# A change to a kernel

A Trainium2 kernel in raw Bass. Each change is traced through the code before it is run; then its result is given, and at the end why.

## The inputs

The reference program's inputs, by name, type and shape:

~~~text
L0_attn_x: float32 [32, 256, 128]
L0_attn_Wkqv: float32 [16, 128, 264]
L0_attn_bkqv: float32 [16, 264]
L0_attn_Wp: float32 [128, 128]
L0_attn_bp: float32 [128]
L0_ffn_gate_w: float32 [16, 128]
L0_ffn_e_bias: float32 [16]
L0_ffn_gate_proj: float32 [16, 64, 128]
L0_ffn_up_proj: float32 [16, 64, 128]
L0_ffn_down_proj: float32 [16, 128, 64]
L0_ffn_shared_gate_w: float32 [64, 128]
L0_ffn_shared_up_w: float32 [64, 128]
L0_ffn_shared_down_w: float32 [128, 64]
L1_attn_wq: float32 [128, 128]
L1_attn_wk: float32 [128, 128]
L1_attn_wv: float32 [128, 128]
L1_attn_wo: float32 [128, 128]
L1_ffn_w1: float32 [128, 512]
L1_ffn_b1: float32 [512]
L1_ffn_w2: float32 [512, 128]
L1_ffn_b2: float32 [128]
~~~

## The kernel

This version passes the check below. Parts that the changes do not touch are left out, as marked.

~~~python
from contextlib import ExitStack
import concourse.bass as bass
from concourse import mybir
ALU = mybir.AluOpType
ACT = mybir.ActivationFunctionType
F32 = mybir.dt.float32
BF16 = mybir.dt.bfloat16
F32R = mybir.dt.float32r
AX_X = mybir.AxisListType.X
P = 128
H = 16
DH = P // H
# ... lines 13 to 16 left out
E = 16
INTER = 64
NG = 4
# ... lines 20 to 22 left out
SCALING = 2.5
PAIRS = E // 2
BLOCKS = PAIRS + 1
CHUNK = 512
# ... lines 27 to 37 stand in the diff
    if isinstance(count, int) and count <= 0:
        return
    engine.wait_ge(semaphore, count)
def pe_split_product(nc, out, hi, lo, other_hi, other_lo, stop):
    nc.tensor.matmul(out, hi, other_hi, start=True, stop=False)
    nc.tensor.matmul(out, hi, other_lo, start=False, stop=False)
    return nc.tensor.matmul(out, lo, other_hi, start=False, stop=stop)
class Names:
    def __init__(self, nc, stack):
        self.nc, self.stack = nc, stack
    def sb(self, name, shape, dt=F32):
        return self.stack.enter_context(self.nc.sbuf_tensor(name, shape, dt))
    def ps(self, name, shape, dt=F32):
        return self.stack.enter_context(self.nc.psum_tensor(name, shape, dt))
    def sem(self, name):
        return self.stack.enter_context(self.nc.semaphore(name))
# ... lines 54 to 69 stand in the diff
        wqT = m.sb("wqT", [P, H, P])
        wkT = m.sb("wkT", [P, H, P])
        exact = m.sb("exact", [P, 2, 512])
# ... lines 73 to 86 stand in the diff
        DVE_COPY, ACT_COPY, ROUND, FOLD = range(4)
        def job(kind, parts, cols, items, dst):
            jobs.append((kind, parts, cols, items, dst))
        def transposes(kind, sources, dst, parts=P):
            items = [(slice(P * i, P * i + s.shape[0]), s, None) for i, s in enumerate(sources)]
            cols = P * len(sources) if sources[0].shape[0] == P else sources[0].shape[0]
            job(kind, parts, cols, items, dst)
# ... lines 94 to 110 left out
        transposes(DVE_COPY, [b1_rows[:, :]], keep.b1T[:, :])
        gates = len(jobs)
# ... lines 113 to 120 stand in the diff
        transposes(DVE_COPY, [down_cols[:, E, :]], keep.downT[0:INTER, PAIRS, :], parts=INTER)
        late = len(jobs)
# ... lines 123 to 125 left out
        by_act = lambda n: sum(1 for one in jobs[0:n + 1] if one[0] in (ACT_COPY, FOLD))
        with nc.Block() as block:
# ... lines 128 to 134 stand in the diff
                for dst, src in (
                    (bq_rows[:, :], io["L0_attn_bkqv"][:, P:2 * P]),
# ... lines 137 to 141 left out
                    (b1_rows[:, :], io["L1_ffn_b1"].rearrange("(w p) -> w p", p=P)),
                ):
# ... lines 144 to 157 stand in the diff
                    (router_rows[:, :], io["L0_ffn_gate_w"]),
                    (qkvo_rows[:, 0, :], io["L1_attn_wq"]),
                    (qkvo_rows[:, 1, :], io["L1_attn_wk"]),
                    (qkvo_rows[:, 2, :], io["L1_attn_wv"]),
                    (qkvo_rows[:, 3, :], io["L1_attn_wo"]),
# ... lines 163 to 182 stand in the diff
                    nc.gpsimd.tensor_scalar(flat(keep.fold_hi), exact[:, g % 2, :], 1.0, 0.0, ALU.mult, ALU.add
                                            ).then_inc(rounded, 1)
                    pool.wait_ge(rounded, g + 1)
                    nc.gpsimd.tensor_tensor(flat(keep.fold_lo), exact[:, g % 2, :], flat(keep.fold_hi), ALU.subtract
                                            ).then_inc(split, 1)
            @block.tensor
            def _(pe):
                pe.wait_ge(ident_in, 16)
                pe.wait_ge(consts_in, 16)
                for n, (kind, parts, cols, items, dst) in enumerate(jobs):
                    i = n % 8
                    if n == 0:
                        pe.wait_ge(small_in, 16 * 6)
# ... lines 196 to 205 stand in the diff
                    elif n == late:
                        pe.wait_ge(late_in, 16 * 6)
# ... lines 208 to 213 left out
                    for at, (c, lhsT, rhs) in enumerate(items):
                        if rhs is None:
                            rows = lhsT.shape[0]
# ... lines 217 to 223 left out
            def _(act):
# ... lines 225 to 228 left out
                for n, (kind, parts, cols, items, dst) in enumerate(jobs):
# ... lines 230 to 234 left out
                    if kind == ROUND:
                        src = src.rearrange("p (a b) -> p a b", a=dst[0].shape[1])
                        nc.scalar.copy(dst[0], src).then_inc(hi_done, 1)
# ... lines 238 to 242 left out
                    else:
                        src = src.rearrange("p (a b) -> p a b", a=dst.shape[1])
                        nc.scalar.copy(dst, src).then_inc(read_by_act, 1)
                act.wait_ge(var_done, tiles)
                act.wait_ge(eps_set, 1)
                nc.scalar.activation(std[:, :], keep.mv[:, :, 1], ACT.Sqrt, bias=eps[:, 0:1]).then_inc(std_done, 1)
            @block.vector
            def _(dve):
                v = nc.vector
                def stats(some):
                    for t in some:
                        if t % (4 * TB) == 0:
                            dve.wait_ge(x_in[t // (4 * TB)], 16)
                        v.bn_stats(keep.stats[:, t, :], keep.x[:, t, :]).then_inc(stats_done, 1)
                def aggregates(some):
                    dve.wait_ge(stats_done, some[-1] + 1)
                    for t in some:
                        v.bn_aggr(keep.mv[:, t, :], keep.stats[:, t, :]).then_inc(var_done, 1)
                dve.wait_ge(consts_in, 16)
# ... lines 262 to 264 left out
                for n, (kind, parts, cols, items, dst) in enumerate(jobs):
# ... lines 266 to 276 left out
                    if kind == ROUND:
                        hi, lo = dst
# ... lines 279 to 282 left out
                    else:
                        if len(dst.shape) == 3:
                            src = src.rearrange("p (a b) -> p a b", a=dst.shape[1])
# ... lines 286 to 293 stand in the diff
                v.scalar_tensor_tensor(out=keep.shift[:, :], in0=keep.mv[:, :, 0], scalar=-1.0,
                                       in1=keep.rstd[:, :], op0=ALU.mult, op1=ALU.mult)
def rstd_of_all(nc, keep, tiles, name):
    with ExitStack() as stack:
        m = Names(nc, stack)
        std, eps = m.sb(f"std_{name}", [P, tiles]), m.sb(f"eps_{name}", [P, 1])
        eps_set, std_done = m.sem(f"eps_set_{name}"), m.sem(f"std_done_{name}")
        inverted = m.sem(f"inverted_{name}")
        with nc.Block() as block:
            @block.scalar
            def _(act):
                act.wait_ge(eps_set, 1)
                nc.scalar.activation(std[:, :], keep.mv[:, :, 1], ACT.Sqrt, bias=eps[:, 0:1]).then_inc(std_done, 1)
            @block.vector
            def _(dve):
                nc.vector.memset(eps[:, :], LN_EPS).then_inc(eps_set, 1)
                dve.wait_ge(std_done, 1)
                nc.vector.reciprocal(keep.rstd[:, :], std[:, :]).then_inc(inverted, 1)
                dve.wait_ge(inverted, 1)
                nc.vector.scalar_tensor_tensor(out=keep.shift[:, :], in0=keep.mv[:, :, 0], scalar=-1.0,
                                               in1=keep.rstd[:, :], op0=ALU.mult, op1=ALU.mult)
def causal_attention(nc, keep, batches):
    pairs = batches // 2
# ... lines 317 to 326 left out
    with ExitStack() as stack:
# ... lines 328 to 331 left out
        x_hi = m.sb("x_hi", [P, 2, W2], F32R)
        x_lo = m.sb("x_lo", [P, 2, W2], F32R)
# ... lines 334 to 346 left out
        g_ps = m.ps("g_ps", [P, 512])
# ... lines 348 to 350 left out
        misc = m.ps("misc0", [P, 512])
        set_up, cleared, stats_done = m.sem("set_up"), m.sem("cleared"), m.sem("stats_done1")
        v_cleared, var_done, mv_kept = m.sem("v_cleared0"), m.sem("var_done1"), m.sem("mv_kept1")
        xh_done, xh_turned, xTs_done = m.sem("xh_done"), m.sem("xh_turned"), m.sem("xTs_done")
        x_rounded, x_split, bp_added = m.sem("x_rounded"), m.sem("x_split"), m.sem("bp_added")
        v_ready, v_done = m.sem("v_ready"), m.sem("v_done")
        g_ready, g_taken, g_rounded, g_split = m.sem("g_ready"), m.sem("g_taken"), m.sem("g_rounded"), m.sem("g_split")
        s_ready, max_done, exp_done = m.sem("s_ready"), m.sem("max_done"), m.sem("exp_done")
        p_turned, pT_done, pT0_done, pv_done = m.sem("p_turned"), m.sem("pT_done"), m.sem("pT0_done"), m.sem("pv_done")
        o_copied, o_turned, rec_done, attn_done = m.sem("o_copied"), m.sem("o_turned"), m.sem("rec_done"), m.sem("attn_done")
        attn_turned, attnT_done, proj_ready, res_done = m.sem("attn_turned"), m.sem("attnT_done"), m.sem("proj_ready"), m.sem("res_done")
# ... lines 362 to 384 left out
        def pe_fold(pe, p, h, i):
# ... lines 386 to 388 left out
            pe_split_product(nc, g_ps[:, :], keep.fold_hi[:, h, :], keep.fold_lo[:, h, :], x_hi[:, i, :],
                             x_lo[:, i, :], True).then_inc(g_ready, 1)
        def pe_scores(pe, p, s, i):
# ... lines 392 to 400 left out
            hi, lo = (part[:, gb, heads_of(s), keys] for part in (g_hi, g_lo))
# ... lines 402 to 548 left out
        def dve_residual(dve, p):
            dve.wait_ge(proj_ready, p + 1)
            dve.wait_ge(bp_added, p + 1)
            xs = keep.x[:, bass.ds(p * PT, PT), :]
            nc.vector.tensor_tensor(xs, misc[:, :].rearrange("p (t d) -> p t d", t=PT), xs, ALU.add
                                    ).then_inc(res_done, 1)
# ... lines 555 to 574 left out
        with nc.Block() as block:
            @block.tensor
            def _(pe):
# ... lines 578 to 615 left out
            def _(act):
# ... lines 617 to 642 left out
            def _(pool):
                nc.gpsimd.memset(xh[:, :, P - 1:P], 1.0).then_inc(set_up, 1)
                nc.gpsimd.memset(ones[:, :], 1.0).then_inc(cleared, 1)
                pool.wait_ge(cleared, 1)
                pool_split_x(pool, 0, 0)
                pool_add_bias(pool, 0)
                for h in range(GH):
                    pool_fold(pool, 0, h)
                def body(p, i, first, last):
                    for s in range(SLOTS):
                        f = fold_in(p, s)
                        if f and not (last and s >= SLOTS - 6):
                            pool_fold(pool, *f)
                        if not last:
                            if s == NORM_AT + 1:
                                pool_add_bias(pool, p + 1)
                            if s == XTURN_AT + 1:
                                pool_split_x(pool, p + 1, 1 - i)
                over_turns(pool, body)
            @block.vector
            def _(dve):
# ... lines 664 to 666 left out
                def body(p, i, first, last):
                    for s in range(SLOTS):
                        if not first and s == PROJECT_AT + 1:
                            dve.wait_ge(res_done, p)
                        if not first and s == PROJECT_AT + 2:
                            dve.wait_ge(stats_done, p * PT)
                        if not first and s == PROJECT_AT + 3:
                            dve.wait_ge(var_done, p * PT)
# ... lines 675 to 701 left out
                dve.wait_ge(res_done, pairs)
                dve_stats(END)
                dve.wait_ge(stats_done, pairs * PT)
                dve_aggregate(END)
                dve.wait_ge(var_done, pairs * PT)
# ... lines 707 to 721 left out
def moe(nc, keep, tiles):
    pairs = tiles // (2 * TC)
# ... lines 724 to 733 stand in the diff
        xTs = m.sb("xTs1", [P, 2, CHUNK])
# ... lines 735 to 741 stand in the diff
        nth = m.sb("nth", [P, T2 * E])
        run = m.sb("run", [P, T2 * E])
        test = m.sb("test", [P, T2, E])
# ... lines 745 to 747 left out
        grank = m.sb("grank", [P, T2, NG])
        gtest = m.sb("gtest", [P, T2, NG])
# ... lines 750 to 782 stand in the diff
                last = nc.tensor.transpose(misc[:, t * P:(t + 1) * P], xh[:, i, t, :], keep.ident)
            last.then_inc(xh_turned, 1)
# ... lines 785 to 790 left out
        def pe_turn_weights(pe, c, i, pair, taken):
            pe.wait_ge(wst_done, pair + 1)
# ... lines 793 to 807 stand in the diff
            after(act, xh_turned, c - 1)
            for t in range(TC):
# ... lines 810 to 812 left out
        def act_xT(act, c, i):
# ... lines 814 to 816 left out
            nc.scalar.copy(xTs[:, i, :], misc[:, :]).then_inc(xTs_done, 1)
# ... lines 818 to 821 left out
        def act_score(act, r):
            act.wait_ge(l_copied, 2 * r + 2)
            after(act, wst_done, r)
# ... lines 825 to 832 stand in the diff
                taken[0] += 1
                ins.then_inc(step, 1)
                dve.wait_ge(step, taken[0])
            v = nc.vector
            def group_ranks(distances):
                for d in distances:
                    lo, hi = slice(0, NG - d), slice(d, NG)
# ... lines 840 to 880 left out
            elif part == 5:
# ... lines 882 to 886 left out
                then(v.tensor_tensor(test[:, :, :], above[:, :, :], score[:, :, :], ALU.mult))
            else:
# ... lines 889 to 904 stand in the diff
        def dve_residual(dve, c):
            dve.wait_ge(down_done, (c + 1) * BLOCKS)
            xs = keep.x[:, bass.ds(c * TC, TC), :]
            nc.vector.tensor_tensor(xs, y_ps[:, :].rearrange("p (t d) -> p t d", t=TC), xs, ALU.add).then_inc(res_done, 1)
        def dve_stats(c):
            for t in range(TC):
                nc.vector.bn_stats(part_stats[:, t, :], keep.x[:, c * TC + t, :]).then_inc(stats_done, 1)
        def dve_aggregate(c):
            for t in range(TC):
                nc.vector.bn_aggr(part_mv[:, t, :], part_stats[:, t, :]).then_inc(var_done, 1)
        def dve_keep_moments(c):
            nc.vector.tensor_copy(keep.mv[:, bass.ds(c * TC, TC), :], part_mv[:, :, :]).then_inc(mv_kept, 1)
        with nc.Block() as block:
            @block.tensor
            def _(pe):
# ... lines 920 to 964 stand in the diff
                act_xT(act, 0, 0)
                act_norm(act, 1, 1)
                act_logits(act, 0, 0)
# ... lines 968 to 980 stand in the diff
                                    act_norm(act, 2 * p + 2 + at, at)
                                if at - 1 in TURN_AT:
# ... lines 983 to 998 stand in the diff
            def _(pool):
                for g in range(NG):
                    nc.gpsimd.memset(level[:, g:g + 1], float(NG - 1 - g)).then_inc(levels_set, 1)
# ... lines 1002 to 1011 stand in the diff
                    dve_route(dve, 0, part)
                def body(p, first, ahead):
                    for i in range(2):
# ... lines 1015 to 1055 stand in the diff
                dve_residual(dve, chunks - 1)
                dve.wait_ge(res_done, chunks)
                dve_stats(chunks - 1)
                dve.wait_ge(stats_done, chunks * TC)
                dve_aggregate(chunks - 1)
                dve.wait_ge(var_done, chunks * TC)
                dve_keep_moments(chunks - 1)
def hyperbolic_attention(nc, keep, batches):
# ... lines 1064 to 1066 left out
    PITCH = 64
# ... lines 1068 to 1071 left out
    SPARE = 6
    RING = 12
# ... lines 1074 to 1079 left out
    with ExitStack() as stack:
# ... lines 1081 to 1086 left out
        rows = m.sb("rows", [P, 2, TB, H, PITCH], F32R)
# ... lines 1088 to 1102 left out
        misc = m.ps("misc3", [P, 512])
# ... lines 1104 to 1108 left out
        S_ = m.sem
        zeroed, v_cleared, stats_done = S_("zeroed"), S_("v_cleared"), S_("stats_done3")
        var_done, mv_kept = S_("var_done3"), S_("mv_kept3")
# ... lines 1112 to 1120 left out
        attn_turned, attnT_done, proj_ready, res_done = S_("attn_turned3"), S_("attnT_done3"), S_("proj_ready3"), S_("res_done3")
# ... lines 1122 to 1227 left out
        def act_roots(act, b, p, i):
            pair, extra = u[:, slot(i, p), :], spare[:, p % SPARE, :]
# ... lines 1230 to 1239 left out
        def act_weights(act, b, p, i, logarithm):
            pair = u[:, slot(i, p), :]
# ... lines 1242 to 1255 left out
        def pool_product(pool, b, p, i):
# ... lines 1257 to 1260 left out
            pair, extra = u[:, slot(i, p), :], spare[:, p % SPARE, :]
# ... lines 1262 to 1336 left out
        def dve_residual(dve, b):
            dve.wait_ge(proj_ready, b + 1)
            xs = keep.x[:, bass.ds(b * TB, TB), :]
            nc.vector.tensor_tensor(xs, misc[:, N:2 * N].rearrange("p (t d) -> p t d", t=TB), xs, ALU.add
                                    ).then_inc(res_done, 1)
# ... lines 1342 to 1362 left out
        with nc.Block() as block:
            @block.tensor
            def _(pe):
# ... lines 1366 to 1411 left out
            def _(act):
# ... lines 1413 to 1450 left out
            def _(pool):
                nc.gpsimd.memset(rows[:, :, :, :, :].bitcast(F32), 0.0).then_inc(v_cleared, 1)
                nc.gpsimd.memset(v[:, :, :, :, DH:ROWS], 0.0).then_inc(v_cleared, 1)
                pool.wait_ge(v_cleared, 2)
                nc.gpsimd.memset(rows[:, 0, :, :, NORM_K:NORM_K + 2].bitcast(F32), 1.0).then_inc(zeroed, 1)
                nc.gpsimd.memset(rows[:, 1, :, :, NORM_Q:NORM_Q + 2].bitcast(F32), 1.0).then_inc(zeroed, 1)
                nc.gpsimd.memset(v[:, :, :, :, DH:VW], 1.0).then_inc(zeroed, 2)
                nc.gpsimd.memset(twos[:, :], 2.0).then_inc(v_cleared, 1)
                pool.wait_ge(v_cleared, 3)
                def body(b, i, one_before, two_before, three_before, one_after, two_after):
                    for p in PRODUCTS:
                        pool_product(pool, b, p, i)
                    for p in range(HP):
                        pool_sum(pool, b, p, i)
                over_batches(pool, body)
            @block.vector
            def _(dve):
# ... lines 1468 to 1533 left out
def mlp(nc, io, keep, y_dram, tiles):
    pairs = tiles // (2 * TC)
    chunks = 2 * pairs
    with ExitStack() as stack:
# ... lines 1538 to 1546 left out
        y_ps = [m.ps(f"y_ps4{i}", [P, 512]) for i in range(2)]
# ... lines 1548 to 1552 left out
        with nc.Block() as block:
            @block.tensor
            def _(pe):
# ... lines 1556 to 1588 left out
            def _(act):
                def body(p, first):
                    for i in range(2):
                        c = 2 * p + i
                        act.wait_ge(xh_turned, c + 1)
                        if not first:
                            act.wait_ge(h_ready, (c - 1) * WB)
                        nc.scalar.copy(xTs[:, i, :], x_ps[:, :]).then_inc(xT_done, 1)
                        for w in range(WB):
                            act.wait_ge(h_ready, c * WB + w + 1)
                            if not first:
                                act.wait_ge(y_ready, c - 1)
                            nc.scalar.activation(hidden[:, i, w, :], h_ps[w][:, :], ACT.Relu,
                                                 bias=keep.b1T[:, w:w + 1]).then_inc(relu_done, 1)
                over_pairs(act, pairs, body)
            @block.vector
            def _(dve):
                b2 = keep.biases[:, R_B2:R_B2 + P].unsqueeze(1).to_broadcast([P, TC, P])
                def norm(c, i):
                    after(dve, xh_turned, c - 1)
                    for t in range(TC):
                        n = c * TC + t
                        nc.vector.tensor_scalar(xh[:, i, t, :], keep.x[:, n, :], keep.mv[:, n, 0:1],
                                                keep.rstd_col(n), ALU.subtract, ALU.mult).then_inc(xh_done, 1)
# ... lines 1613 to 1631 left out
            def _(sp):
                sp.dma_start(w1[:, :], io["L1_ffn_w1"]).then_inc(weights_in, 16)
                sp.dma_start(w2[:, :, :], io["L1_ffn_w2"].rearrange("(w p) d -> p w d", p=P)).then_inc(weights_in, 16)
                dram = y_dram.rearrange("b (j p) d -> p (b j) d", p=P)
                def body(p, first):
                    for i in range(2):
                        c = 2 * p + i
                        sp.wait_ge(y_done, c + 1)
                        sp.dma_start(dram[:, bass.ds(c * TC, TC), :], y[:, i, :, :]).then_inc(stored[i], 16)
                over_pairs(sp, pairs, body)
                for i in range(2):
                    sp.wait_ge(stored[i], 16 * pairs)
class Kept:
    def __init__(self, m, tiles):
# ... lines 1646 to 1650 left out
        self.ident_f = m.sb("ident", [P, P])
        self.ident = self.ident_f[:, :]
        self.biases = m.sb("biases", [P, R_WIDTH])
        self.qkvoT = m.sb("qkvoT", [P, 4, P])
# ... lines 1655 to 1667 stand in the diff
        return self.shift[:, bass.ds(t, 1)] if not isinstance(t, int) else self.shift[:, t:t + 1]
    def rstd_col(self, t):
        return self.rstd[:, bass.ds(t, 1)] if not isinstance(t, int) else self.rstd[:, t:t + 1]
def two_blocks(nc, io, out, batches, stop=9):
    tiles = batches * TB
    with ExitStack() as stack:
        keep = Kept(Names(nc, stack), tiles)
# ... lines 1675 to 1690 left out
        with nc.Block() as block:
            @block.sync
            def _(sp):
                y = out.rearrange("b (j p) d -> p (b j) d", p=P)
                sp.dma_start(y, keep.x[:, :, :]).then_inc(stored, 16)
                sp.wait_ge(stored, 16)
def constants():
# ... lines 1698 to 1700 left out
    c[:, C_MASK:C_MASK + P] = np.triu(np.full((P, P), -3e38), 1)
    c[:, C_ZSUM:C_ZSUM + P] = np.eye(P)
# ... lines 1703 to 1711 stand in the diff
    "L0_ffn_gate_proj", "L0_ffn_up_proj", "L0_ffn_down_proj", "L0_ffn_shared_gate_w", "L0_ffn_shared_up_w",
    "L0_ffn_shared_down_w", "L1_attn_wq", "L1_attn_wk", "L1_attn_wv", "L1_attn_wo", "L1_ffn_w1", "L1_ffn_b1",
    "L1_ffn_w2", "L1_ffn_b2",
)
def kernel(**inputs):
# ... lines 1717 to 1722 left out
    io = {name: nc.dram_tensor(name, a.shape, mybir.dt.from_np(a.dtype), kind="ExternalInput").ap()
# ... lines 1724 to 1729 left out
~~~

## The check

Each version is built for the chip and then run in the instruction-level simulator with its race detector on. The run must end, and the outputs must be finite and agree with the reference within bounds. A version can fail by a data race, a semaphore race, a deadlock, NaN or inf, wrong values, a read of memory that it has not written, or a refusal by the build. The simulator fills memory that was never written with NaN and refuses most reads of bytes that still belong to an earlier tile.

## Change 1, to the kernel above

~~~diff
--- before.py
+++ after.py
@@ -27,11 +27,10 @@
 TC = CHUNK // P
 WIDTH = 512
 WB = WIDTH // P
-PARTS = 3
 BIG = 1e15
 TINY = 1e-15
 DEN_MIN = 1e-6
-C_IDENT, C_MASK, C_ZSUM, C_LAST, C_SEL, C_WIDTH = 0, P, 2 * P, 3 * P, 4 * P, 4 * P + PAIRS * P
+C_IDENT, C_MASK, C_ZSUM, C_LAST, C_WIDTH = 0, P, 2 * P, 3 * P, 4 * P
 R_BP, R_EB, R_B2, R_WIDTH = 0, P, P + E, 2 * P + E
 ROWS = 32
 def after(engine, semaphore, count):
@@ -54,16 +53,16 @@
 def load_and_fold(nc, io, keep, tiles):
     with ExitStack() as stack:
         m = Names(nc, stack)
-        consts = m.sb("consts_sb", [P, C_SEL])
-        sel_rows = m.sb("sel_rows", [2 * E, PAIRS * P])
+        consts = m.sb("consts_sb", [P, C_WIDTH])
         wkqv = m.sb("wkqv", [P, H, 2 * P + DH])
         bq_rows = m.sb("bq_rows", [H, P])
         b1_rows = m.sb("b1_rows", [WB, P])
         bias_row = m.sb("bias_row", [1, R_WIDTH])
         bv_row = m.sb("bv_row", [1, P])
         ones_row = m.sb("ones_row", [1, P])
-        gate_rows = m.sb("gate_rows", [P, BLOCKS, P])
-        up_rows = m.sb("up_rows", [P, BLOCKS, P])
+        gate_rows = m.sb("gate_rows", [P, PAIRS, P])
+        up_rows = m.sb("up_rows", [P, PAIRS, P])
+        shared_rows = m.sb("shared_rows", [P, P])
         down_cols = m.sb("down_cols", [P, E + 1, INTER])
         router_rows = m.sb("router_rows", [E, P])
         qkvo_rows = m.sb("qkvo_rows", [P, 4, P])
@@ -73,14 +72,14 @@
         std = m.sb("std_attn", [P, tiles])
         eps = m.sb("eps_attn", [P, 1])
         bank = [m.ps(f"prep{i}", [P, 512]) for i in range(8)]
-        ident_in, consts_in, sel_in = m.sem("ident_in"), m.sem("consts_in"), m.sem("sel_in")
+        ident_in, consts_in = m.sem("ident_in"), m.sem("consts_in")
         small_in, late_in = m.sem("small_in"), m.sem("late_in")
         gate_in, up_in, down_in = m.sem("gate_in"), m.sem("up_in"), m.sem("down_in")
         wkqv_in = [m.sem(f"wkqv_in{n}") for n in range(H // 4)]
         x_in = [m.sem(f"x_in{t}") for t in range(0, tiles, 4 * TB)]
         ones_set, rounded = m.sem("ones_set"), m.sem("rounded")
         split, hi_done = m.sem("fold_split"), m.sem("weights_rounded")
-        sel_cleared, eps_set = m.sem("sel_cleared"), m.sem("eps_set")
+        eps_set = m.sem("eps_set")
         stats_done, var_done, std_done, inverted = m.sem("stats_done0"), m.sem("var_done0"), m.sem("std_done0"), m.sem("inverted0")
         bank_full, read_by_dve, read_by_act = m.sem("bank_full"), m.sem("read_by_dve"), m.sem("read_by_act")
         jobs = []
@@ -113,8 +112,9 @@
         for rows, pair in ((gate_rows, keep.gateT), (up_rows, keep.upT)):
             for j0 in (0, 4):
                 transposes(ROUND, [rows[:, j, :] for j in range(j0, j0 + 4)], tuple(t[:, j0:j0 + 4, :] for t in pair))
-            transposes(ROUND, [rows[0:INTER, PAIRS, :]], tuple(t[:, PAIRS:PAIRS + 1, 0:INTER] for t in pair))
-        ups, downs = gates + 3, len(jobs)
+        ups, shared = gates + 2, len(jobs)
+        transposes(ROUND, [shared_rows[:, :]], tuple(t[:, PAIRS:PAIRS + 1, :] for t in keep.gateT))
+        downs = len(jobs)
         down = down_cols[:, 0:E, :].rearrange("p (j e) i -> p j (e i)", e=2)
         for j0 in (0, 4):
             transposes(ACT_COPY, [down[:, j, :] for j in range(j0, j0 + 4)], keep.downT[:, j0:j0 + 4, :])
@@ -128,7 +128,7 @@
             @block.sync
             def _(sp):
                 sp.dma_start(keep.ident, io["consts"][:, C_IDENT:C_IDENT + P]).then_inc(ident_in, 16)
-                sp.dma_start(consts[:, :], io["consts"][:, 0:C_SEL]).then_inc(consts_in, 16)
+                sp.dma_start(consts[:, :], io["consts"]).then_inc(consts_in, 16)
                 w = io["L0_attn_Wkqv"].rearrange("h d e -> d h e")
                 sp.dma_start(wkqv[:, 0:4, :], w[:, 0:4, :]).then_inc(wkqv_in[0], 16)
                 row = lambda name: io[name].rearrange("(a n) -> a n", a=1)
@@ -144,14 +144,14 @@
                     sp.dma_start(dst, src).then_inc(small_in, 16)
                 for g in range(1, H // 4):
                     sp.dma_start(wkqv[:, 4 * g:4 * g + 4, :], w[:, 4 * g:4 * g + 4, :]).then_inc(wkqv_in[g], 16)
-                sp.dma_start(gate_rows[:, 0:PAIRS, :],
+                sp.dma_start(gate_rows[:, :, :],
                              io["L0_ffn_gate_proj"].rearrange("e i d -> (e i) d").rearrange("(j p) d -> p j d", p=P)
                              ).then_inc(gate_in, 16)
-                sp.dma_start(gate_rows[0:INTER, PAIRS, :], io["L0_ffn_shared_gate_w"]).then_inc(gate_in, 16)
-                sp.dma_start(up_rows[:, 0:PAIRS, :],
+                sp.dma_start(shared_rows[0:INTER, :], io["L0_ffn_shared_gate_w"]).then_inc(gate_in, 16)
+                sp.dma_start(up_rows[:, :, :],
                              io["L0_ffn_up_proj"].rearrange("e i d -> (e i) d").rearrange("(j p) d -> p j d", p=P)
                              ).then_inc(up_in, 16)
-                sp.dma_start(up_rows[0:INTER, PAIRS, :], io["L0_ffn_shared_up_w"]).then_inc(up_in, 16)
+                sp.dma_start(shared_rows[INTER:P, :], io["L0_ffn_shared_up_w"]).then_inc(up_in, 16)
                 sp.dma_start(down_cols[:, 0:E, :], io["L0_ffn_down_proj"].rearrange("e d i -> d e i")).then_inc(down_in, 16)
                 sp.dma_start(down_cols[:, E, :], io["L0_ffn_shared_down_w"]).then_inc(down_in, 16)
                 for dst, src in (
@@ -163,20 +163,12 @@
                     (keep.wp[:, :], io["L0_attn_Wp"]),
                 ):
                     sp.dma_start(dst, src).then_inc(late_in, 16)
-                sp.dma_start(sel_rows[:, :], io["consts"][0:2 * E, C_SEL:C_WIDTH]).then_inc(sel_in, 16)
                 sp.wait_ge(late_in, 16 * 6)
                 sp.wait_ge(small_in, 16 * 6)
             @block.gpsimd
             def _(pool):
                 nc.gpsimd.memset(eps[:, :], LN_EPS).then_inc(eps_set, 1)
                 nc.gpsimd.memset(ones_row[:, :], 1.0).then_inc(ones_set, 1)
-                for part in keep.gateT + keep.upT:
-                    nc.gpsimd.memset(part[:, PAIRS, INTER:P].bitcast(F32), 0.0).then_inc(ones_set, 1)
-                nc.gpsimd.memset(keep.downT[:, PAIRS, :], 0.0).then_inc(ones_set, 1)
-                pool.wait_ge(ones_set, 6)
-                for at in range(2 * E, P, 2 * E):
-                    nc.gpsimd.memset(keep.sel[at:at + 2 * E, :].bitcast(F32), 0.0).then_inc(sel_cleared, 1)
-                    pool.wait_ge(sel_cleared, at // (2 * E))
                 for g in range(H // 4):
                     flat = lambda part: part[:, 4 * g:4 * g + 4, :].rearrange("p a b -> p (a b)")
                     pool.wait_ge(read_by_act, by_act(turned + g))
@@ -196,10 +188,13 @@
                     elif n < turned:
                         pe.wait_ge(wkqv_in[(n - 1) // 2], 16)
                     elif n == biased:
-                        pe.wait_ge(ones_set, 6)
+                        pe.wait_ge(ones_set, 1)
                     elif n == gates:
                         pe.wait_ge(gate_in, 32)
                     elif n == ups:
+                        pe.wait_ge(up_in, 32)
+                    elif n == shared:
+                        pe.wait_ge(gate_in, 32)
                         pe.wait_ge(up_in, 32)
                     elif n == downs:
                         pe.wait_ge(down_in, 32)
@@ -286,8 +281,6 @@
                         if 0 < n < turned:
                             src, dst = src[:, :, 0:P - 1], dst[:, :, 0:P - 1]
                         v.tensor_copy(dst, src).then_inc(read_by_dve, 1)
-                dve.wait_ge(sel_in, 16)
-                v.tensor_copy(keep.sel[0:2 * E, :], sel_rows[:, :])
                 dve.wait_ge(std_done, 1)
                 v.reciprocal(keep.rstd[:, :], std[:, :]).then_inc(inverted, 1)
                 dve.wait_ge(inverted, 1)
@@ -724,10 +717,11 @@
     chunks = 2 * pairs
     T2 = 2 * TC
     PARTS_OF_ROUTE = 7
-    TAKEN = (0, 5, 11, 16, 17, 19, 23, 28)
+    TAKEN = (0, 5, 11, 16, 17, 19, 23, 26)
     STEPS = TAKEN[-1]
-    TURN_AT, LOGITS_AT, WEIGHTS_AT = (1, 3), (2, 4), 6
-    SCORE_AT, SPLIT_AT, ROUTE_AT = 5, (2, 14), (6, 7, 8, 10, 12, 13, 15)
+    TURN_AT, LOGITS_AT, WEIGHTS_AT = (1, 3), (2, 4), (13, 14)
+    SCORE_AT, SPLIT_AT, ROUTE_AT = 5, (2, 14), (6, 7, 8, 9, 10, 11, 12)
+    RING, LAG = 3, 2
     with ExitStack() as stack:
         m = Names(nc, stack)
         xh = m.sb("xh1", [P, 2, TC, P])
@@ -735,7 +729,6 @@
         logits = m.sb("logits", [P, T2, E])
         score = m.sb("score", [P, T2, E])
         choice = m.sb("choice", [P, T2, E])
-        rank = m.sb("rank", [P, T2, E])
         top = m.sb("top", [P, T2, 8])
         above = m.sb("above", [P, T2, E])
         tied = m.sb("tied", [P, T2, E])
@@ -750,33 +743,35 @@
         total = m.sb("total", [P, T2])
         inv = m.sb("inv", [P, T2])
         level = m.sb("level", [P, NG])
-        wst = m.sb("wst", [P, T2, 2 * E], F32R)
-        wT = m.sb("wT", [P, 2, CHUNK], F32R)
+        weight = m.sb("weight", [P, T2, E])
+        wT = m.sb("wT", [E, 2, CHUNK])
+        w_all = m.sb("w_all", [P, 2, PAIRS, CHUNK])
+        w_rows = nc.dram_tensor("w_rows", [2, E, CHUNK], F32).ap()
         x_hi = m.sb("x_hi2", [P, 2, CHUNK], F32R)
         x_lo = m.sb("x_lo2", [P, 2, CHUNK], F32R)
-        act_g = m.sb("act_g", [P, 2, CHUNK])
+        act_g = m.sb("act_g", [P, RING, CHUNK])
         gated = m.sb("gated", [P, 2, CHUNK])
-        inter = m.sb("inter", [P, 2, CHUNK])
+        inter = m.sb("inter", [P, RING, CHUNK])
         part_stats = m.sb("part_stats1", [P, TC, 6])
         part_mv = m.sb("part_mv1", [P, TC, 2])
-        g_ps = [m.ps(f"eg_ps{i}", [P, 512]) for i in range(2)]
-        u_ps = [m.ps(f"eu_ps{i}", [P, 512]) for i in range(2)]
-        w_ps = [m.ps(f"ew_ps{i}", [P, 512]) for i in range(2)]
+        g_ps = [m.ps(f"eg_ps{i}", [P, 512]) for i in range(RING)]
+        u_ps = [m.ps(f"eu_ps{i}", [P, 512]) for i in range(RING)]
         misc = m.ps("misc1", [P, 512])
         y_ps = m.ps("y_ps", [P, 512])
         xh_done, xh_turned, xTs_done = m.sem("xh_done1"), m.sem("xh_turned1"), m.sem("xTs_done1")
         l_ready, l_copied, scored = m.sem("l_ready"), m.sem("l_copied"), m.sem("scored")
         levels_set, step, wst_done = m.sem("levels_set"), m.sem("route_step"), m.sem("wst_done")
-        w_turned, wT_done, wT_cleared = m.sem("w_turned"), m.sem("wT_done"), m.sem("wT_cleared")
+        w_turned, wT_done = m.sem("w_turned"), m.sem("wT_done")
+        w_written, w_in = [m.sem(f"w_written{i}") for i in range(2)], [m.sem(f"w_in{i}") for i in range(2)]
         x_rounded, x_split = m.sem("x_rounded2"), m.sem("x_split")
-        g_ready, u_ready, w_ready = m.sem("eg_ready"), m.sem("eu_ready"), m.sem("ew_ready")
+        g_ready, u_ready = m.sem("eg_ready"), m.sem("eu_ready")
         silu_done, gated_done, inter_done = m.sem("silu_done"), m.sem("gated_done"), m.sem("inter_done")
         down_done, res_done, stats_done = m.sem("down_done"), m.sem("res_done2"), m.sem("stats_done2")
         var_done, mv_kept = m.sem("var_done2"), m.sem("mv_kept2")
         def pe_turn_x(pe, c, i):
             pe.wait_ge(xh_done, (c + 1) * TC)
             if i == 0:
-                after(pe, wT_done, c - 1)
+                after(pe, wT_done, c)
             else:
                 pe.wait_ge(l_copied, c)
             for t in range(TC):
@@ -793,15 +788,16 @@
             after(pe, wT_done, c)
             pe.wait_ge(l_copied, taken)
             for t in range(TC):
-                last = nc.tensor.transpose(misc[0:2 * E, t * P:(t + 1) * P], wst[:, i * TC + t, :].bitcast(F32), keep.ident)
+                last = nc.tensor.transpose(misc[0:E, t * P:(t + 1) * P], weight[:, i * TC + t, :], keep.ident)
             last.then_inc(w_turned, 1)
         def pe_down(pe, n, j, q, c, first):
             pe.wait_ge(inter_done, n + 1)
             if j == 0 and not first:
                 pe.wait_ge(res_done, c)
+            rows = P if j < PAIRS else INTER
             for t in range(TC):
-                last = nc.tensor.matmul(y_ps[:, t * P:(t + 1) * P], inter[:, q, t * P:(t + 1) * P],
-                                        keep.downT[:, j, :], start=(j == 0 and t == 0),
+                last = nc.tensor.matmul(y_ps[:, t * P:(t + 1) * P], inter[0:rows, q, t * P:(t + 1) * P],
+                                        keep.downT[0:rows, j, :], start=(j == 0 and t == 0),
                                         stop=(j == BLOCKS - 1), skip_group_check=True)
             last.then_inc(down_done, 1)
         def act_norm(act, c, i):
@@ -825,8 +821,8 @@
             nc.scalar.activation(score[:, :, :], logits[:, :, :], ACT.Sigmoid).then_inc(scored, 1)
         def act_wT(act, c, i):
             act.wait_ge(w_turned, c + 1)
-            after(act, w_ready, (c - 1) * PAIRS)
-            nc.scalar.copy(wT[0:2 * E, i, :], misc[0:2 * E, :]).then_inc(wT_done, 1)
+            after(act, w_written[i], (c // 2) * 16 if isinstance(c, int) else (c - i) * 8)
+            nc.scalar.copy(wT[:, i, :], misc[0:E, :]).then_inc(wT_done, 1)
         def dve_route(dve, r, part):
             taken = [r * STEPS + TAKEN[part]]
             def then(ins):
@@ -889,16 +885,14 @@
                 then(v.tensor_reduce(total[:, :], test[:, :, :], AX_X, ALU.add))
                 then(v.tensor_scalar(total[:, :], total[:, :], 1e-20, None, ALU.add))
                 then(v.reciprocal(inv[:, :], total[:, :]))
-                then(v.scalar_tensor_tensor(out=rank[:, :, :], in0=test[:, :, :], scalar=SCALING,
-                                            in1=inv[:, :].unsqueeze(2).to_broadcast([P, T2, E]),
-                                            op0=ALU.mult, op1=ALU.mult))
                 after(dve, w_turned, 2 * r)
-                then(v.tensor_copy(wst[:, :, 0:E], rank[:, :, :]))
-                v.tensor_tensor(wst[:, :, E:2 * E], rank[:, :, :], wst[:, :, 0:E], ALU.subtract).then_inc(wst_done, 1)
+                v.scalar_tensor_tensor(out=weight[:, :, :], in0=test[:, :, :], scalar=SCALING,
+                                       in1=inv[:, :].unsqueeze(2).to_broadcast([P, T2, E]),
+                                       op0=ALU.mult, op1=ALU.mult).then_inc(wst_done, 1)
             assert taken[0] == r * STEPS + TAKEN[part + 1] if isinstance(r, int) else True
         def dve_split_x(dve, c, i):
             dve.wait_ge(xTs_done, c + 1)
-            after(dve, u_ready, (c - 1) * BLOCKS)
+            after(dve, g_ready, (c - 1) * BLOCKS)
             nc.vector.tensor_copy(x_hi[:, i, :], xTs[:, i, :]).then_inc(x_rounded, 1)
             dve.wait_ge(x_rounded, c + 1)
             nc.vector.tensor_tensor(x_lo[:, i, :], xTs[:, i, :], x_hi[:, i, :], ALU.subtract).then_inc(x_split, 1)
@@ -920,45 +914,40 @@
                 for c in range(2):
                     pe_turn_x(pe, c, c)
                     pe_logits(pe, c, c)
-                pe_turn_weights(pe, 0, 0, 0, 2)
-                pe.wait_ge(wT_cleared, P // (2 * E) - 1)
                 def body(p, first, ahead):
                     for i in range(2):
                         c = 2 * p + i
                         for j in range(BLOCKS):
                             at = i * BLOCKS + j
-                            q = at % 2
+                            q = at % RING
                             n = c * BLOCKS + j
                             early = first and i == 0
-                            if not (early and j < 2):
-                                pe.wait_ge(silu_done, n - 1)
+                            if not (early and j < RING):
+                                pe.wait_ge(silu_done, n - RING + 1)
+                                pe.wait_ge(inter_done, n - RING + 1)
                             if j == 0:
                                 pe.wait_ge(x_split, c + 1)
+                            if j < PAIRS:
+                                pe_split_product(nc, u_ps[q][:, :], keep.upT[0][:, j, :], keep.upT[1][:, j, :],
+                                                 x_hi[:, i, :], x_lo[:, i, :], True).then_inc(u_ready, 1)
                             pe_split_product(nc, g_ps[q][:, :], keep.gateT[0][:, j, :], keep.gateT[1][:, j, :],
                                              x_hi[:, i, :], x_lo[:, i, :], True).then_inc(g_ready, 1)
-                            if not (early and j < 2):
-                                pe.wait_ge(inter_done, n - 1)
-                            pe_split_product(nc, u_ps[q][:, :], keep.upT[0][:, j, :], keep.upT[1][:, j, :],
-                                             x_hi[:, i, :], x_lo[:, i, :], True).then_inc(u_ready, 1)
-                            if j < PAIRS:
-                                if j == 0:
-                                    pe.wait_ge(wT_done, c + 1)
-                                nc.tensor.matmul(w_ps[q][:, :], keep.sel[:, j * P:(j + 1) * P], wT[:, i, :],
-                                                 start=True, stop=True).then_inc(w_ready, 1)
+                            if first and at == 1:
+                                pe_turn_weights(pe, 0, 0, 0, 2)
+                                pe_turn_weights(pe, 1, 1, 0, 2)
                             if ahead and at in TURN_AT:
                                 pe_turn_x(pe, 2 * p + 2 + TURN_AT.index(at), TURN_AT.index(at))
                             if ahead and at in LOGITS_AT:
                                 pe_logits(pe, 2 * p + 2 + LOGITS_AT.index(at), LOGITS_AT.index(at))
-                            if at == WEIGHTS_AT:
-                                pe_turn_weights(pe, c + 1, 1, p, 2 * p + 4 if ahead else chunks)
-                            if j > 0:
-                                pe_down(pe, n - 1, j - 1, 1 - q, c, early)
+                            if ahead and at in WEIGHTS_AT:
+                                pe_turn_weights(pe, 2 * p + 2 + WEIGHTS_AT.index(at), WEIGHTS_AT.index(at), p + 1, 2 * p + 4)
+                            if j >= LAG:
+                                pe_down(pe, n - LAG, j - LAG, (at - LAG) % RING, c, early)
                             elif not early:
-                                pe_down(pe, n - 1, BLOCKS - 1, 1 - q, c - 1, False)
-                    if ahead:
-                        pe_turn_weights(pe, 2 * p + 2, 0, p + 1, 2 * p + 4)
+                                pe_down(pe, n - LAG, BLOCKS + j - LAG, (at - LAG) % RING, c - 1, False)
                 over_pairs_ahead(pe, pairs, body)
-                pe_down(pe, chunks * BLOCKS - 1, BLOCKS - 1, 1, chunks - 1, False)
+                for j in range(BLOCKS - LAG, BLOCKS):
+                    pe_down(pe, (chunks - 1) * BLOCKS + j, j, (BLOCKS + j) % RING, chunks - 1, False)
             @block.scalar
             def _(act):
                 act_norm(act, 0, 0)
@@ -968,13 +957,12 @@
                 act_xT(act, 1, 1)
                 act_logits(act, 1, 1)
                 act_score(act, 0)
-                act_wT(act, 0, 0)
                 def body(p, first, ahead):
                     for i in range(2):
                         c = 2 * p + i
                         for j in range(BLOCKS):
                             at = i * BLOCKS + j
-                            q = at % 2
+                            q = at % RING
                             n = c * BLOCKS + j
                             if ahead:
                                 if at < 2:
@@ -983,16 +971,21 @@
                                     act_xT(act, 2 * p + 2 + TURN_AT.index(at - 1), TURN_AT.index(at - 1))
                                 if at - 1 in LOGITS_AT:
                                     act_logits(act, 2 * p + 2 + LOGITS_AT.index(at - 1), LOGITS_AT.index(at - 1))
-                            if at == WEIGHTS_AT + 1:
-                                act_wT(act, c + 1, 1)
+                                if at - 1 in WEIGHTS_AT:
+                                    act_wT(act, 2 * p + 2 + WEIGHTS_AT.index(at - 1), WEIGHTS_AT.index(at - 1))
+                            if first and at == 1:
+                                act_wT(act, 0, 0)
+                                act_wT(act, 1, 1)
                             act.wait_ge(g_ready, n + 1)
-                            if not (first and i == 0 and j < 2):
-                                act.wait_ge(inter_done, n - 1)
-                            nc.scalar.activation(act_g[:, q, :], g_ps[q][:, :], ACT.Silu).then_inc(silu_done, 1)
+                            if not (first and i == 0 and j < RING):
+                                act.wait_ge(inter_done, n - RING + 1)
+                            if j < PAIRS:
+                                nc.scalar.activation(act_g[:, q, :], g_ps[q][:, :], ACT.Silu).then_inc(silu_done, 1)
+                            else:
+                                nc.scalar.activation(act_g[INTER:P, q, :], g_ps[q][0:INTER, :], ACT.Silu
+                                                     ).then_inc(silu_done, 1)
                             if ahead and at == SCORE_AT:
                                 act_score(act, p + 1)
-                    if ahead:
-                        act_wT(act, 2 * p + 2, 0)
                 over_pairs_ahead(act, pairs, body)
                 nc.scalar.preload_act_table_set("sqrt_and_others")
             @block.gpsimd
@@ -1002,10 +995,24 @@
                 nc.gpsimd.memset(run[:, :], 1.0).then_inc(levels_set, 1)
                 pool.wait_ge(levels_set, NG + 1)
                 nc.gpsimd.memset(run[:, :].rearrange("p (t e) -> p t e", e=E)[:, :, 0:1], 0.0).then_inc(levels_set, 1)
+            @block.sync
+            def _(sp):
+                def spread_weights(p, first):
+                    for i in range(2):
+                        c = 2 * p + i
+                        sp.wait_ge(wT_done, c + 1)
+                        sp.dma_start(w_rows[i], wT[:, i, :]).then_inc(w_written[i], 16)
+                        sp.wait_ge(w_written[i], 16 * (p + 1))
+                        if not first:
+                            sp.wait_ge(inter_done, (c - 1) * BLOCKS)
+                        for e in range(2):
+                            of_pairs = w_rows[i].rearrange("(j e) n -> e j n", e=2)[e]
+                            sp.dma_start(w_all[e * INTER:(e + 1) * INTER, i, :, :],
+                                         of_pairs.partition_broadcast(INTER)).then_inc(w_in[i], 16)
+                for p in range(pairs):
+                    spread_weights(p, p == 0)
             @block.vector
             def _(dve):
-                for at in range(2 * E, P, 2 * E):
-                    nc.vector.memset(wT[at:at + 2 * E, :, :].bitcast(F32), 0.0).then_inc(wT_cleared, 1)
                 dve_split_x(dve, 0, 0)
                 dve.wait_ge(levels_set, NG + 2)
                 for part in range(PARTS_OF_ROUTE):
@@ -1015,41 +1022,44 @@
                         c = 2 * p + i
                         for j in range(BLOCKS):
                             at = i * BLOCKS + j
-                            q = at % 2
+                            q = at % RING
                             n = c * BLOCKS + j
                             early = first and i == 0
                             if at == SPLIT_AT[0]:
                                 dve_split_x(dve, 2 * p + 1, 1)
                             if ahead and at == SPLIT_AT[1]:
                                 dve_split_x(dve, 2 * p + 2, 0)
+                            if j == 3 and not early:
+                                dve.wait_ge(res_done, c)
+                            if j == 4 and not early:
+                                dve.wait_ge(stats_done, c * TC)
+                            if j == 5 and not early:
+                                dve.wait_ge(var_done, c * TC)
                             dve.wait_ge(silu_done, n + 1)
-                            dve.wait_ge(u_ready, n + 1)
-                            if not (early and j < 2):
-                                dve.wait_ge(down_done, n - 1)
-                            if j == 2 and not early:
-                                dve.wait_ge(res_done, c)
-                            if j == 3 and not early:
-                                dve.wait_ge(stats_done, c * TC)
-                            if j == 4 and not early:
-                                dve.wait_ge(var_done, c * TC)
                             if j < PAIRS:
-                                nc.vector.tensor_tensor(gated[:, q, :], u_ps[q][:, :], act_g[:, q, :],
+                                m2 = c * PAIRS + j
+                                dve.wait_ge(u_ready, m2 + 1)
+                                nc.vector.tensor_tensor(gated[:, j % 2, :], u_ps[q][:, :], act_g[:, q, :],
                                                         ALU.mult).then_inc(gated_done, 1)
-                                dve.wait_ge(gated_done, c * PAIRS + j + 1)
-                                dve.wait_ge(w_ready, c * PAIRS + j + 1)
-                                nc.vector.tensor_tensor(inter[:, q, :], w_ps[q][:, :], gated[:, q, :],
+                                if j == 0:
+                                    dve.wait_ge(w_in[i], 32 * (p + 1))
+                                dve.wait_ge(gated_done, m2 + 1)
+                                if not (early and j < RING):
+                                    dve.wait_ge(down_done, n - RING + 1)
+                                nc.vector.tensor_tensor(inter[:, q, :], gated[:, j % 2, :], w_all[:, i, j, :],
                                                         ALU.mult).then_inc(inter_done, 1)
                             else:
-                                nc.vector.tensor_tensor(inter[:, q, :], u_ps[q][:, :], act_g[:, q, :],
+                                dve.wait_ge(down_done, n - RING + 1)
+                                nc.vector.tensor_tensor(inter[0:INTER, q, :], g_ps[q][INTER:P, :], act_g[INTER:P, q, :],
                                                         ALU.mult).then_inc(inter_done, 1)
-                            if j == 2 and not early:
+                            if j == 1 and not early:
+                                dve_residual(dve, c - 1)
+                            if j == 3 and not early:
                                 dve_stats(c - 1)
-                            if j == 3 and not early:
+                            if j == 4 and not early:
                                 dve_aggregate(c - 1)
-                            if j == 4 and not early:
+                            if j == 5 and not early:
                                 dve_keep_moments(c - 1)
-                            if j == 0 and not early:
-                                dve_residual(dve, c - 1)
                             if ahead and at in ROUTE_AT:
                                 dve_route(dve, p + 1, ROUTE_AT.index(at))
                 over_pairs_ahead(dve, pairs, body)
@@ -1655,13 +1665,12 @@
         self.b1T = m.sb("b1T", [P, WB])
     def first_block(self, m):
         self.mask = m.sb("mask", [P, N])
-        self.sel = m.sb("sel", [P, PAIRS * P], F32R)
         self.fold_hi = m.sb("fold_hi", [P, H, P], F32R)
         self.fold_lo = m.sb("fold_lo", [P, H, P], F32R)
         self.wv0 = m.sb("wv0", [P, P])
         self.wp = m.sb("wp", [P, P])
         self.gateT = tuple(m.sb(f"gateT_{part}", [P, BLOCKS, P], F32R) for part in ("hi", "lo"))
-        self.upT = tuple(m.sb(f"upT_{part}", [P, BLOCKS, P], F32R) for part in ("hi", "lo"))
+        self.upT = tuple(m.sb(f"upT_{part}", [P, PAIRS, P], F32R) for part in ("hi", "lo"))
         self.downT = m.sb("downT", [P, BLOCKS, P])
         self.routerT = m.sb("routerT", [P, E])
     def shift_col(self, t):
@@ -1703,9 +1712,6 @@
     c[P - 1, C_ZSUM:C_ZSUM + P] = -1
     c[P - 1, C_ZSUM + P - 1] = 0
     c[0, C_LAST + P - 1] = 1
-    for part in range(PARTS):
-        for e in range(E):
-            c[part * E + e, C_SEL + e * INTER:C_SEL + (e + 1) * INTER] = 1
     return c
 _INPUTS = (
     "L0_attn_x", "L0_attn_Wkqv", "L0_attn_bkqv", "L0_attn_Wp", "L0_attn_bp", "L0_ffn_gate_w", "L0_ffn_e_bias",
~~~

### Trace

1. The diff, hunk by hunk.
 - Constants: PARTS and C_SEL go; C_WIDTH becomes 4P.
 - load_and_fold buffers and semaphores: sel_rows, sel_in and sel_cleared go; gate_rows and up_rows shrink to PAIRS; shared_rows is new.
 - Jobs: the two half-width shared jobs become one; `ups`, `shared` and `downs` are renumbered.
 - SP and Pool there: shared DMAs are retargeted, memsets removed.
 - PE and DVE there: `ones_set` is awaited at 1, a `shared` wait is added, the sel copy goes.
 - moe constants and buffers: TAKEN, WEIGHTS_AT, ROUTE_AT, RING 3, LAG 2; weight, wT [E], w_all, DRAM w_rows; three g_ps, three u_ps, no w_ps.
 - moe helpers: pe_turn_x, pe_turn_weights, pe_down, act_wT, the last route part, dve_split_x.
 - moe bodies on PE, ACT and DVE, and a new SP program.
 - Kept: sel goes, upT gets PAIRS blocks. constants(): the sel fill goes.

2. Job numbers. Gate adds 2 jobs and up 2, so `ups, shared = gates + 2, len(jobs)` gives gates+2 and gates+4, and downs is gates+5. The shared source is [128,128], and its targets `t[:, PAIRS:PAIRS + 1, :]` are [128,1,128]. Rows 0:64 come from the gate DMA and 64:128 from the up DMA; the PE waits for 32 on both semaphores. The counters in the left-out lines of that loop cannot be checked; the printed `by_act` is computed from the list.

3. Do removed clears leave unwritten bytes? gateT block 8 is now written in all 128 columns. upT has no block 8. downT block 8 is written only in `[0:INTER, PAIRS, :]`, and pe_down reads `keep.downT[0:rows, j, :]` with rows = 64 there. ones_set now receives one increment and its printed wait is 1. Closed.

4. PSUM: 3 + 3 + misc + y_ps is 8 banks of 2 KiB, which fits. In SBUF w_all adds 32768 bytes, act_g and inter 2048 each; rank 512 and wst 1024 go while weight adds 512; sel and upT give back 5120. The total depends on tiles, which is left out.

5. The ring. A pair has 18 blocks and 18 % 3 = 0, so slots continue across pairs. PE block n waits silu_done and inter_done at n-2, which covers blocks up to n-3, the previous owner of slot q. ACT block n waits inter_done n-2 before act_g[q]; the gated product reading act_g n-3 was awaited before inter n-3. DVE waits down_done n-2 before inter[q], covering down n-3. For the first three blocks no owner exists. Closed.

6. Down products at lag 2. At block 0 of chunk 1, n = 9: pe_down(7, 7, (9-2)%3 = 1), and block 7 used 7%3 = 1. At at = 0 of pair 1, n = 18: down 16, slot (-2)%3 = 1 = 16%3. The tail issues j = 7 and 8 with slots 16%3 and 17%3. The total is chunks*9, which dve_residual expects.

7. Does the moved residual deadlock? DVE at j = 1 of chunk c waits down_done c*9. The last one, (c-1, 8), is issued by PE at j = 1 and needs inter_done n-1, already done. PE at j = 2 then runs pe_down j = 0, which waits `res_done, c`, coming from that residual. Stats after j = 3, aggregate after 4 and moments after 5 each have the matching wait at the head of the same j. Closed, and y_ps is safe as well.

8. Block 8. ACT reads `g_ps[q][0:INTER, :]` and writes `act_g[INTER:P, q, :]`; DVE reads `g_ps[q][INTER:P, :]` with act_g at 64, writing inter at 0. DVE waits silu_done n+1 first, so the bank is not shared in time. Only one tensor input is in PSUM, as the Trainium skill's PSUM page requires, and all starts are 0 or 64. The two-SBUF-input product, gated with w_all, starts both at partition 0. Legal.

9. Gated slots: is gated[j%2] overwritten while inter j-2 still reads it? No down_done wait precedes it now. DVE is strict FIFO by the tensor engine page, and at n-1 it waited for the gated product issued after inter n-2. That later completion follows the earlier read. Closed. At a chunk change j = 0 follows slot user j = 6, farther back.

10. Route counts. The last part had five `then`s (23 to 28) and now has three (23 to 26); the assert holds. weight is written after `w_turned, 2 * r`, so both transposes of the previous pair are done. Its inputs inv and test were awaited. The next round's writes to them follow scored, which follows `after(act, wst_done, r)`.

11. Weight start. DVE at block 0 waits w_in[0] = 32. PE issues blocks 0 and 1 without waits on inter, then turns chunks 0 and 1; the second waits wT_done 1, which ACT gives at at = 1 before its g_ready wait. SP follows wT_done 1. DVE routed round 0 earlier. No cycle. pe_turn_x(2, 0) next waits wT_done 2, so misc is free.

12. Weight steady state. Route part 6 runs on DVE after block 12; PE at 13 waits wst_done p+2. DVE block 12 needs g 12 and down up to 9, both issued earlier. ACT at 14 copies, PE at 14 turns the second after wT_done 2p+3, ACT at 15 copies. act_wT waits w_written[i] = 16(p+1), reached when pair p's row write landed. Closed.

13. DRAM and w_all. SP waits `w_written[i], 16 * (p + 1)` before reading w_rows. Is the next write of w_rows[i] ordered after the two broadcast reads, since SP never waits w_in? The next write needs wT_done 2p+3, given by ACT at at = 14. ACT at 13 waited inter_done 18p+11, so blocks 0 and 9 were done, and they waited w_in[0] and w_in[1] at 32(p+1). Ordered, and that also keeps the next increments of w_in behind the wait. w_all[i] is refilled after `inter_done, (c - 1) * BLOCKS`: chunk c-2 is finished.

14. Broadcast contents. Row 2j+e goes to partitions e*64 to e*64+63, block j; shape [64,8,512] on both sides. Gate rows of pair j hold expert 2j, then 2j+1. The values agree. The destination steps partitions in dim 0 only.

15. dve_split_x now waits g_ready (c-1)*9. g is issued after u in each block, and the TensorE page says matmuls complete in program order, so both readers of x_hi are done. u_ready is counted as c*8+j+1, matching eight increments per chunk. Closed.

16. Forecast: no fault was found. The riskiest new access is the rewrite of w_rows under outstanding broadcast reads; it is closed by ACT's `act.wait_ge(inter_done, n - RING + 1)` at block 13, after DVE's `dve.wait_ge(w_in[i], 32 * (p + 1))`. What remains open are left-out counters and the SBUF total. A pass is expected.

Verdict before the run: it passes the check (chance of passing: 80 in 100).

### Result

The version passed the check. It also gave the right result on a Trainium2 chip.

## Why change 1 passed

A near version deadlocked:

~~~text
DeadlockException: Deadlock detected!
simulate(): machine quiescent with 40 timeline(s) still parked — deadlock:
  core 0 I-7538: parked on SemWait { wait: SyncWait { sync_type: semaphore, id: 177, ant_name: Some("wT_done"), wait_mode: sem_ge_imm, wait_value: Some(1), wait_reg: None }, receive_overhead_ns: 29 }
  core 0 I-8396: parked on SemWait { wait: SyncWait { sync_type: semaphore, id: 168, ant_name: Some("xh_turned1"), wait_mode: sem_ge_imm, wait_value: Some(3), wait_reg: None }, receive_overhead_ns: 4 }
  core 0 I-8803: parked on SemWait { wait: SyncWait { sync_type: semaphore, id: 177, ant_name: Some("wT_done"), wait_mode: sem_ge_imm, wait_valu
~~~

From that version to this one:

~~~diff
--- before.py
+++ after.py
@@ -772,5 +772,5 @@
             pe.wait_ge(xh_done, (c + 1) * TC)
             if i == 0:
-                after(pe, wT_done, c - 1)
+                after(pe, wT_done, c)
             else:
                 pe.wait_ge(l_copied, c)
@@ -933,4 +933,7 @@
                             pe_split_product(nc, g_ps[q][:, :], keep.gateT[0][:, j, :], keep.gateT[1][:, j, :],
                                              x_hi[:, i, :], x_lo[:, i, :], True).then_inc(g_ready, 1)
+                            if first and at == 1:
+                                pe_turn_weights(pe, 0, 0, 0, 2)
+                                pe_turn_weights(pe, 1, 1, 0, 2)
                             if ahead and at in TURN_AT:
                                 pe_turn_x(pe, 2 * p + 2 + TURN_AT.index(at), TURN_AT.index(at))
@@ -939,7 +942,4 @@
                             if ahead and at in WEIGHTS_AT:
                                 pe_turn_weights(pe, 2 * p + 2 + WEIGHTS_AT.index(at), WEIGHTS_AT.index(at), p + 1, 2 * p + 4)
-                            if early and j == LAG:
-                                pe_turn_weights(pe, 0, 0, 0, 2)
-                                pe_turn_weights(pe, 1, 1, 0, 2)
                             if j >= LAG:
                                 pe_down(pe, n - LAG, j - LAG, (at - LAG) % RING, c, early)
@@ -974,5 +974,5 @@
                                 if at - 1 in WEIGHTS_AT:
                                     act_wT(act, 2 * p + 2 + WEIGHTS_AT.index(at - 1), WEIGHTS_AT.index(at - 1))
-                            if first and at == LAG:
+                            if first and at == 1:
                                 act_wT(act, 0, 0)
                                 act_wT(act, 1, 1)
~~~

The easiest place to break is block 1 of the first pair, where weight turns and the next x turn share `misc`. On PE, `if first and at == 1:` stands before `if ahead and at in TURN_AT:`. So `pe_turn_weights` for chunks 0 and 1 is issued before `pe_turn_x(2, 0)` waits on `wT_done`. ACT runs both `act_wT` calls at its own block 1, before `act.wait_ge(g_ready, n + 1)`, so `wT_done` reaches 2.

In the near version these calls stood at `LAG`, block 2. PE at block 1 entered `pe_turn_x(2, 0)` and waited `wT_done` at c - 1 = 1, with no weight turn yet issued. ACT at block 2 ran `act_xT` for chunk 2 before `act_wT`, and waited `xh_turned1` at 3, which only that x turn supplies. The message shows both values. It names no engines; SP also waits `wT_done` at 1, so which parked id is PE is only likely.

`after(pe, wT_done, c)` makes the wait 2. In the new order a count of c - 1 = 1 would already be met when chunk 1's weight turn is issued, since that turn waits for the same count, and the x turn could overwrite `misc` while ACT copies chunk 1 (not run). The rule follows from each engine having its own instruction stream: an engine parked at a wait issues none of its later calls, so the increments it waits for must not depend on a call behind that wait.

The trace in hindsight. The forecast was right. Step 11 decided it: it follows the weight start, ends in "No cycle", and has `pe_turn_x(2, 0)` wait `wT_done` 2, the place where the near version deadlocked. Step 16 ranked the `w_rows` rewrite as riskier; its closing chain holds, 18p+13-2 = 18p+11 covering blocks 0 and 9. Step 2's counters, step 4's unformed SBUF total and step 10's order after `scored` rest on left-out lines. The result settles that the job counters work and that the buffers fit; the chip run gave the right values.

To carry over. When work that releases a shared PSUM bank is moved between loop slots, list each engine's calls in order for the first trip and check that no wait on its semaphore precedes the call that leads to the increment. Then recount the wait so that it covers the last reader of the bank.
